# A change to a kernel

A Trainium2 kernel in Tile for eight cores. Each change is traced through the code before it is run; then its result is given, and at the end why.

## The inputs

From the reference program:

~~~python
kernel_name = 'mk_adaln_d1_jaxref_r4_884b7f'
~~~

The reference program's inputs, by name, type and shape, before any split over the cores:

~~~text
L0_attn_x: bfloat16 [2, 1024, 512]
L0_attn_Wq: bfloat16 [512, 2048]
L0_attn_Wk: bfloat16 [512, 512]
L0_attn_Wv: bfloat16 [512, 512]
L0_attn_Wo: bfloat16 [2048, 512]
L0_ffn_w_gate_up: bfloat16 [4096, 512]
L0_ffn_w_proj: bfloat16 [512, 2048]
L0_c: bfloat16 [2, 512]
L0_wmod: bfloat16 [512, 3072]
~~~

## The kernel

This version passes the check below.

~~~python
import ml_dtypes
import numpy as np
import concourse.bass as bass
import concourse.tile as tile
from concourse import mybir
BF = mybir.dt.bfloat16
F32 = mybir.dt.float32
AF = mybir.ActivationFunctionType
ALU = mybir.AluOpType
AX = mybir.AxisListType
EIGHT = ("core_a", "core_b", "hbm")
GROUPS = [list(range(8))]
S = 1024
def input_shard_spec():
    return {
        "L0_attn_x": (None, EIGHT, None),
        "L0_attn_Wq": (None, EIGHT),
        "L0_attn_Wk": (None, EIGHT),
        "L0_attn_Wv": (None, EIGHT),
        "L0_ffn_w_gate_up": (EIGHT, None),
        "L0_ffn_w_proj": (None, EIGHT),
        "L0_wmod": (None, EIGHT),
    }
def _tables():
    half = 32
    inv = 1.0 / 10000.0 ** (np.arange(half, dtype=np.float32) / half)
    ang = np.arange(S, dtype=np.float32)[:, None] * inv[None, :].astype(np.float32)
    cos = np.cos(ang).T
    sin = np.sin(ang).T
    c = np.tile(cos, (4, 1))
    s = np.concatenate([-sin, sin, -sin, sin], axis=0)
    ident = np.eye(128, dtype=np.float32)
    perm = ident[:, np.arange(128) ^ 32]
    cst = np.concatenate([ident, perm], axis=1)
    rope = np.concatenate([c, s], axis=1)
    return cst.astype(ml_dtypes.bfloat16), rope.astype(ml_dtypes.bfloat16)
class Steps:
    def __init__(self):
        self.now = 0
        self.due = []
    def later(self, delay, fn):
        self.due.append((self.now + delay, fn))
    def tick(self):
        self.now += 1
        run = [f for t, f in self.due if t <= self.now]
        self.due = [(t, f) for t, f in self.due if t > self.now]
        for f in run:
            f()
    def drain(self):
        while self.due:
            self.tick()
def kernel(tc, ins, outs):
    nc = tc.nc
    x, wq, wk, wv, wo = (ins["L0_attn_" + n] for n in ("x", "Wq", "Wk", "Wv", "Wo"))
    wgu, wpr, cin, wmod = (ins[n] for n in ("L0_ffn_w_gate_up", "L0_ffn_w_proj", "L0_c", "L0_wmod"))
    out = outs[0]
    cst_np, rope_np = _tables()
    cst_d = nc.inline_tensor(cst_np, name="cst_tab")
    rope_d = nc.inline_tensor(rope_np, name="rope_tab")
    V, A, G, T = nc.vector, nc.scalar, nc.gpsimd, nc.tensor
    SYNC = mybir.DependencyInfo(mybir.DependencyClass.Sync, mybir.DependencyReason.DATA)
    st = Steps()
    later = st.later
    with (
        tc.sbuf_pool(name="const", bufs=1) as cp,
        tc.sbuf_pool(name="work", bufs=2) as wp,
        tc.sbuf_pool(name="pw", bufs=4) as pw,
        tc.psum_pool(name="ps_o", bufs=2) as ps_o,
        tc.psum_pool(name="ps_g", bufs=2) as ps_g,
    ):
        s_cm = tc.psum_pool(name="ps_s", bufs=2)
        ps_s = s_cm.__enter__()
        def gbank(dt=F32, shape=(128, 512)):
            return ps_g.tile(list(shape), dt, name="g", tag="g")
        def ctile(shape, dt, name):
            return cp.tile(shape, dt, name=name)
        xs = [ctile([128, 512], BF, f"xs{b}") for b in range(2)]
        cst = ctile([128, 256], BF, "cst")
        c8 = ctile([8, 128], BF, "c8")
        wqkv = ctile([128, 4, 448], BF, "wqkv")
        rope = ctile([128, 2, S], BF, "rope")
        wo_sb = ctile([128, 16, 512], BF, "wo_sb")
        zmine = [ctile([128, 512], BF, f"zm{b}") for b in range(2)]
        zall = [ctile([128, 8, 512], BF, f"za{b}") for b in range(2)]
        mmine = ctile([128, 12], BF, "mmine")
        mall = ctile([128, 8, 12], BF, "mall")
        wg_a = ctile([128, 8, 4, 512], BF, "wg_a")
        wp_a = ctile([128, 8, 2, 512], BF, "wp_a")
        ot = [ctile([128, 8, 256], BF, f"ot{b}") for b in range(2)]
        at = [ctile([128, 8, 256], BF, f"at{b}") for b in range(2)]
        ones = ctile([128, 128], BF, "ones")
        okall = ctile([128, 8, 2], BF, "okall")
        tokall = ctile([128, 8, 4], BF, "tokall")
        neghalf = ctile([128, 1], F32, "neghalf")
        qT = [[ctile([128, 2, 512], BF, f"qT{b}{h}") for h in range(2)] for b in range(2)]
        kz = [[ctile([128, 2, 512], BF, f"kz{b}{h}") for h in range(2)] for b in range(2)]
        v1 = [[ctile([128, 4, 65], BF, f"v1{b}{h}") for h in range(2)] for b in range(2)]
        mod = ctile([128, 24, 2], F32, "mod")
        gbc = ctile([128, 2, 2, 512], BF, "gbc")
        wb = [ctile([128, 4, 448], BF, f"wb{b}") for b in range(2)]
        ident, perm = cst[:, 0:128], cst[:, 128:256]
        early_cm = tc.sbuf_pool(name="early", bufs=1)
        ep = early_cm.__enter__()
        wm = ep.tile([128, 4, 384], BF, name="wm")
        wg_in = ep.tile([128, 4, 512], BF, name="wg_in")
        wp_in = ctile([128, 4, 256], BF, "wp_in")
        wg_m = ep.tile([128, 4, 512], BF, name="wg_m")
        wp_m = ctile([128, 2, 512], BF, "wp_m")
        shared = [t[:] for t in (*zall, mall, wg_a, wp_a, okall, tokall, *at)]
        with (
            tc.manual_schedule(),
            tc.collective(replica_groups=GROUPS, shared_outs=shared, sems=19) as cc,
        ):
            sem = iter(cc.sems)
            def exchange(dst, src, block=False, **pat):
                s_ = next(sem)
                inc = cc.remote_dma_broadcast_einops(dst, src, remote_sem=s_, **pat)
                return cc.wait_inc(s_, inc, acquire=[dst], block_collective=block)
            nc.sync.dma_start(out=xs[0][:], in_=x[0])
            nc.scalar.dma_start(out=c8[:], in_=cin[:, :].rearrange("b (k p) -> (b k) p", p=128))
            nc.scalar.dma_start(out=cst[:, 0:128], in_=cst_d[:, 0:128])
            nc.sync.dma_start(out=wm[:], in_=wmod[:, :].rearrange("(k p) n -> p k n", p=128))
            nc.scalar.dma_start(out=wg_in[:], in_=wgu[:, :].rearrange("(t p) d -> p t d", p=128))
            nc.sync.dma_start(out=xs[1][:], in_=x[1])
            nc.sync.dma_start(out=wqkv[:, :, 0:256], in_=wq[:, :].rearrange("(k p) n -> p k n", p=128))
            nc.scalar.dma_start(out=wqkv[:, :, 256:320], in_=wk[:, :].rearrange("(k p) n -> p k n", p=128))
            nc.sync.dma_start(out=wqkv[:, :, 320:384], in_=wk[:, :].rearrange("(k p) n -> p k n", p=128))
            nc.scalar.dma_start(out=wqkv[:, :, 384:448], in_=wv[:, :].rearrange("(k p) n -> p k n", p=128))
            zero = ctile([128, 128], BF, "zero")
            V.memset(zero[:], 0.0)
            for b in range(2):
                for h in range(2):
                    V.memset(kz[b][h][64:128, 0, :], 0.0)
                    V.memset(kz[b][h][0:64, 1, :], 0.0)
            G.memset(neghalf[:], -0.5)
            G.memset(ones[:], 1.0)
            for b in range(2):
                for h in range(2):
                    G.memset(v1[b][h][:, :, 64:65], 1.0)
            sel = ctile([128, 2], BF, "sel")
            G.memset(sel[:], 0.0)
            G.memset(sel[0:64, 0:1], 1.0)
            G.memset(sel[64:128, 1:2], 1.0)
            def warm(n):
                w_ = ps_o.tile([128, 512], F32, name="warm", tag="o")
                for _ in range(n):
                    T.matmul(w_[:], lhsT=zero[:], rhs=zero[:].unsqueeze(1).broadcast_to([128, 4, 128]), start=True, stop=True)
            def rstd(var_ap, mul, eps, name):
                ve = wp.tile([128, 1], F32, name="ve_" + name, tag="ve")
                V.tensor_scalar(out=ve[:], in0=var_ap, scalar1=mul, scalar2=eps, op0=ALU.mult, op1=ALU.add)
                rs = wp.tile([128, 1], F32, name="rs_" + name, tag="rs")
                G.tensor_tensor(out=rs[:], in0=ve[:], in1=neghalf[:], op=ALU.pow)
                return rs
            def ln_stats(src, name):
                s6 = wp.tile([128, 6], F32, name="st_" + name, tag="st")
                V.bn_stats(out=s6[:], in_=src)
                mv = wp.tile([128, 2], F32, name="mv_" + name, tag="mv")
                V.bn_aggr(out=mv[:], in_=s6[:])
                return mv, rstd(mv[:, 1:2], 1.0, 1e-5, name)
            def ln_apply(src, dst, mv, rs):
                return V.tensor_scalar(out=dst, in0=src, scalar1=mv[:, 0:1], scalar2=rs[:], op0=ALU.subtract, op1=ALU.mult)
            def transpose4(src_chunks):
                pt = gbank(BF, (128, 4, 128))
                for i, s_ in enumerate(src_chunks):
                    T.transpose(pt[:, i, :], s_, ident)
                return pt
            v3 = lambda a: a.rearrange("p (g e) -> p g e", e=64)
            def quant(src, n, name, pool_):
                ng = n // 64
                sc = wp.tile([128, 4 * ng], F32, name="sc" + name, tag="sc")
                scb = ctile([128, 4 * ng], BF, "scb" + name)
                th = ctile([128, 4 * ng], F32, "th" + name)
                dst = pool_.tile([128, 4, n], BF, name="q" + name)
                ab = [pool_.tile([128, n], BF, name="ab" + name, tag="ab" + name, bufs=4) for t in range(4)]
                sg = [pool_.tile([128, n], BF, name="sg" + name, tag="sg" + name, bufs=4) for t in range(4)]
                def red(t0, t1):
                    V.tensor_reduce(out=sc[:, t0 * ng:t1 * ng], in_=src[:, t0:t1, :].rearrange("p t (g e) -> p (t g) e", e=64),
                                    axis=AX.X, op=ALU.add, apply_absolute_value=True)
                def scales():
                    V.tensor_scalar(out=scb[:], in0=sc[:], scalar1=1.0 / 64.0, scalar2=1e-8, op0=ALU.mult, op1=ALU.max)
                    V.tensor_scalar(out=th[:], in0=scb[:], scalar1=0.501953125, scalar2=None, op0=ALU.mult)
                def act(t):
                    A.activation(ab[t][:], src[:, t, :], AF.Abs)
                    A.activation(sg[t][:], src[:, t, :], AF.Sign)
                def pool(t):
                    bc = lambda a: a[:, t * ng:(t + 1) * ng].unsqueeze(2).broadcast_to([128, ng, 64])
                    G.tensor_tensor(out=v3(sg[t][:]), in0=v3(sg[t][:]), in1=bc(scb[:]), op=ALU.mult)
                    G.tensor_tensor(out=v3(ab[t][:]), in0=v3(ab[t][:]), in1=bc(th[:]), op=ALU.subtract)
                def fin(t):
                    V.scalar_tensor_tensor(out=dst[:, t, :], in0=ab[t][:], scalar=0.0, in1=sg[t][:], op0=ALU.is_gt, op1=ALU.mult)
                return red, scales, act, pool, fin, dst
            g_red, g_scales, g_act, g_pool, g_fin, qg = quant(wg_in, 512, "g", ep)
            def flip(q_, c, dst):
                pt = transpose4([q_[:, t, c * 128:(c + 1) * 128] for t in range(4)])
                later(1, lambda: A.copy(dst[:, c, :], pt[:].rearrange("p a b -> p (a b)")))
            zt = [wp.tile([128, 512], BF, name=f"z{b}", tag="z") for b in range(2)]
            warm(10)
            m0 = ln_stats(xs[0][:], "a0")
            ln_apply(xs[0][:], zt[0][:], *m0)
            cps = ps_o.tile([128, 8], BF, name="cps", tag="o")
            T.transpose(cps[:], c8[:], ident[0:8, 0:8])
            pt = transpose4([zt[0][:, i * 128:(i + 1) * 128] for i in range(4)])
            ct = ctile([128, 8], BF, "ct")
            V.tensor_copy(ct[:], cps[:])
            cth = ctile([128, 8], F32, "cth")
            A.activation(cth[:], ct[:], AF.Tanh, scale=0.5)
            V.tensor_copy(zmine[0][:], pt[:].rearrange("p a b -> p (a b)"))
            exchange(zall[0][:], zmine[0][:], repeat="R p f -> S p R f")
            cs1 = ctile([128, 8], F32, "cs1")
            V.scalar_tensor_tensor(out=cs1[:], in0=cth[:], scalar=1.0, in1=ct[:], op0=ALU.add, op1=ALU.mult)
            csil = ctile([128, 2, 4], BF, "csil")
            V.tensor_scalar(out=csil[:].rearrange("p b k -> p (b k)"), in0=cs1[:], scalar1=0.5, scalar2=None, op0=ALU.mult)
            warm(2)
            mps = ps_o.tile([128, 3, 2], F32, name="mps", tag="o")
            for i in range(3):
                for k in range(4):
                    T.matmul(mps[:, i, :], lhsT=wm[:, k, i * 128:(i + 1) * 128], rhs=csil[:, :, k], start=(k == 0), stop=(k == 3))
            mflat = mps[:].rearrange("p a b -> p (a b)")
            V.tensor_copy(mmine[:, 0:6], mflat)
            m_done = V.tensor_tensor(out=mmine[:, 6:12], in0=mflat, in1=mmine[:, 0:6], op=ALU.subtract)
            exchange(mall[:], mmine[:], repeat="R p f -> S p R f")
            m1 = ln_stats(xs[1][:], "a1")
            warm(13)
            g_red(0, 2)
            ln_apply(xs[1][:], zt[1][:], *m1)
            g_red(2, 4)
            pt1 = transpose4([zt[1][:, i * 128:(i + 1) * 128] for i in range(4)])
            for t in range(3):
                g_act(t)
            z1_done = A.copy(zmine[1][:], pt1[:].rearrange("p a b -> p (a b)"))
            warm(3)
            def after(dma, inst):
                tc.add_manual_dep(dma.ins, inst.ins.name, SYNC, reason="keep the DMA engines free for the exchange")
            after(nc.sync.dma_start(out=cst[:, 128:256], in_=cst_d[:, 128:256]), m_done)
            after(nc.sync.dma_start(out=rope[:], in_=rope_d[:, :].rearrange("p (t s) -> p t s", t=2)), m_done)
            after(nc.sync.dma_start(out=wp_in[:], in_=wpr[:, :].rearrange("(t p) h -> p t h", p=128)), m_done)
            exchange(zall[1][:], zmine[1][:], repeat="R p f -> S p R f")
            V.tensor_tensor(out=mod[:].rearrange("p (r i) b -> p r (i b)", i=3), in0=mall[:, :, 0:6], in1=mall[:, :, 6:12], op=ALU.add)
            sab = ctile([128, 4, 2], BF, "sab")
            V.tensor_copy(sab[:], mod[:, 0:4, :])
            cap = ctile([128, 4, 2], F32, "cap")
            V.tensor_scalar(out=cap[:], in0=mod[:, 4:8, :], scalar1=1.0, scalar2=None, op0=ALU.add)
            def scale_w(b):
                for k in range(4):
                    if k % 2 and b == 0:
                        A.activation(wb[b][:, k, :], wqkv[:, k, :], AF.Copy, scale=cap[:, k, b:b + 1])
                    else:
                        V.tensor_scalar(out=wb[b][:, k, :], in0=wqkv[:, k, :], scalar1=cap[:, k, b:b + 1], scalar2=None, op0=ALU.mult)
            scale_w(0)
            scale_w(1)
            g_scales()
            g_act(3)
            bps = ps_o.tile([128, 3, 2], F32, name="bps", tag="o")
            for m in range(3):
                for k in range(4):
                    T.matmul(bps[:, m, :], lhsT=wqkv[:, k, m * 128:(m + 1) * 128], rhs=sab[:, k, :], start=(k == 0), stop=(k == 3))
            qb = ctile([128, 3, 2], F32, "qb")
            V.tensor_copy(qb[:], bps[:])
            bvp = ps_o.tile([1, 2, 64], F32, name="bvp", tag="o")
            for b in range(2):
                for k in range(4):
                    T.matmul(bvp[:, b, :], lhsT=sab[:, k, b:b + 1], rhs=wqkv[:, k, 384:448], start=(k == 0), stop=(k == 3))
            bv = ctile([1, 2, 64], BF, "bv")
            V.tensor_copy(bv[:], bvp[:])
            cbp = ctile([128, 4, 2], F32, "cbp")
            gate = ctile([128, 2, 4, 2], F32, "gate")
            def gates():
                V.tensor_scalar(out=cbp[:], in0=mod[:, 16:20, :], scalar1=1.0, scalar2=None, op0=ALU.add)
                for gi, base in ((0, 8), (1, 20)):
                    src = mod[:, base:base + 4, :]
                    gs = wp.tile([128, 4, 2], F32, name=f"gs{gi}", tag="gs")
                    V.tensor_scalar(out=gs[:], in0=src, scalar1=0.0, scalar2=2.0, op0=ALU.is_ge, op1=ALU.mult)
                    ng_ = wp.tile([128, 4, 2], F32, name=f"gn{gi}", tag="gn")
                    V.tensor_scalar(out=ng_[:], in0=src, scalar1=-1.0, scalar2=None, op0=ALU.mult)
                    ga_ = wp.tile([128, 4, 2], F32, name=f"gab{gi}", tag="gab")
                    V.tensor_tensor(out=ga_[:], in0=ng_[:], in1=src, op=ALU.max)
                    V.tensor_scalar(out=ga_[:], in0=ga_[:], scalar1=0.25, scalar2=0.5 if gi else 1.0, op0=ALU.max, op1=ALU.mult)
                    V.scalar_tensor_tensor(out=gate[:, gi, :, :], in0=gs[:], scalar=-1.0, in1=ga_[:], op0=ALU.add, op1=ALU.mult)
            def gate_rows(b, gi):
                dg = wp.tile([128, 4, 128], BF, name="dg", tag="dg")
                for k in range(4):
                    V.tensor_scalar(out=dg[:, k, :], in0=ident, scalar1=gate[:, gi, k, b:b + 1], scalar2=None, op0=ALU.mult)
                def mm():
                    gp = gbank()
                    T.matmul(gp[:], lhsT=ones[:], rhs=dg[:].rearrange("p a b -> p (a b)"), start=True, stop=True)
                    later(1, lambda: A.copy(gbc[:, b, gi, :], gp[:]))
                later(1, mm)
            nm = [ctile([128, 6], BF, f"nm{b}") for b in range(2)]
            qk_scale = [ctile([128, 1], F32, f"qks{b}") for b in range(2)]
            ok = ctile([128, 2], BF, "ok")
            def norm_mm(b, m, half, sq):
                nps = gbank(F32, (128, 4, 2))
                for j in range(4):
                    T.matmul(nps[:, j, :], lhsT=sq[:, j * 128:(j + 1) * 128], rhs=sel[:], start=True, stop=True)
                V.tensor_reduce(out=nm[b][:, 2 * m + half:2 * m + half + 1], in_=nps[:].rearrange("p a b -> p (a b)"),
                                axis=AX.X, op=ALU.max)
            def norm_atoms(b):
                F = {}
                def a0():
                    n2 = wp.tile([128, 2], BF, name="n2", tag="n2")
                    V.tensor_reduce(out=n2[:, 0:1], in_=nm[b][:, 0:4], axis=AX.X, op=ALU.max)
                    V.tensor_reduce(out=n2[:, 1:2], in_=nm[b][:, 4:6], axis=AX.X, op=ALU.max)
                    F["n2"] = n2
                def a1():
                    tp = gbank(BF, (1, 2, 128))
                    for i in range(2):
                        T.transpose(tp[:, i, :], F["n2"][:, i:i + 1], ident)
                    F["tp"] = tp
                def a2():
                    m2 = wp.tile([1, 2], F32, name="m2", tag="m2")
                    V.tensor_reduce(out=m2[:], in_=F["tp"][:], axis=AX.X, op=ALU.max)
                    pr = wp.tile([1, 1], F32, name="npr", tag="npr")
                    V.tensor_tensor(out=pr[:], in0=m2[:, 0:1], in1=m2[:, 1:2], op=ALU.mult)
                    sc = wp.tile([1, 1], BF, name="nsc", tag="nsc")
                    V.tensor_scalar(out=sc[:], in0=pr[:], scalar1=64.0 * 3600.0, scalar2=0.125, op0=ALU.is_le, op1=ALU.mult)
                    F["sc"] = sc
                def a3():
                    bp = gbank(F32, (128, 1))
                    T.matmul(bp[:], lhsT=ones[0:1, :], rhs=F["sc"][:], start=True, stop=True)
                    F["bp"] = bp
                def a4():
                    V.tensor_copy(qk_scale[b][:], F["bp"][:])
                    V.tensor_copy(ok[:, b:b + 1], F["bp"][:])
                return [a0, a1, a2, a3, a4]
            def send_ok():
                exchange(okall[:], ok[:], repeat="R p f -> S p R f")
            def load_flag():
                lo = ctile([128, 1], F32, "lo")
                V.tensor_reduce(out=lo[:], in_=okall[:].rearrange("p r f -> p (r f)"), axis=AX.X, op=ALU.min)
                redo = ctile([128, 1], mybir.dt.int32, "redo")
                V.tensor_scalar(out=redo[:], in0=lo[:], scalar1=0.0, scalar2=None, op0=ALU.is_equal)
                return nc.values_load(redo[0:1, 0:1], min_val=0, max_val=1)
            def exact_attention(b, ps_t):
                sf = zall[0][:].rearrange("p r f -> p (r f)").bitcast(F32)[:, 0:1024]
                pf = zall[1][:].rearrange("p r f -> p (r f)")[:, 0:1024]
                ptf = zall[1][:].rearrange("p r f -> p (r f)")[:, 1024:2048]
                on = wp.tile([128, 4, 64], BF, name="onx", tag="on")
                mx = wp.tile([128, 2], F32, name="mx", tag="rc")
                for qi in range(8):
                    n = (qi + 1) * 128
                    for h in range(4):
                        hf, m = h % 2, h // 2
                        ps = slice(64 * hf, 64 * hf + 64)
                        for c in range(0, n, 512):
                            w = min(512, n - c)
                            s_ = ps_t.tile([128, 512], F32, name="sx", tag="t")
                            T.matmul(s_[:, 0:w], lhsT=qT[b][qi // 4][ps, m, qi % 4 * 128:qi % 4 * 128 + 128],
                                     rhs=kz[b][c // 512][ps, hf, 0:w], start=True, stop=True)
                            A.activation(sf[:, c:c + w], s_[:, 0:w], AF.Copy, scale=0.125)
                        G.affine_select(out=sf[:, n - 128:n], in_=sf[:, n - 128:n], pattern=[[-1, 128]], base=0, channel_multiplier=1,
                                        compare_op=ALU.is_ge, fill=-3.0e38)
                        V.tensor_reduce(out=mx[:, 0:1], in_=sf[:, 0:n], axis=AX.X, op=ALU.max)
                        V.tensor_scalar(out=sf[:, 0:n], in0=sf[:, 0:n], scalar1=mx[:, 0:1], scalar2=-1.0e4, op0=ALU.subtract, op1=ALU.max)
                        A.activation(pf[:, 0:n], sf[:, 0:n], AF.Exp)
                        pt = gbank(BF, (128, 8, 128))
                        for kb in range(qi + 1):
                            T.transpose(pt[:, kb, :], pf[:, kb * 128:(kb + 1) * 128], ident)
                        V.tensor_copy(ptf[:, 0:n], pt[:].rearrange("p a b -> p (a b)")[:, 0:n])
                        o = ps_o.tile([128, 65], F32, name="ox", tag="o")
                        for kb in range(qi + 1):
                            T.matmul(o[:], lhsT=ptf[:, kb * 128:(kb + 1) * 128], rhs=v1[b][kb // 4][:, kb % 4, :], start=(kb == 0), stop=(kb == qi))
                        V.reciprocal(out=mx[:, 1:2], in_=o[:, 64:65])
                        V.tensor_scalar(out=on[:, h, :], in0=o[:, 0:64], scalar1=mx[:, 1:2], scalar2=None, op0=ALU.mult)
                    pt = gbank(BF, (128, 8, 128))
                    for c in range(2):
                        T.transpose(pt[:, c, :], on[:, 2 * c:2 * c + 2, :].rearrange("p a b -> p (a b)"), ident)
                    V.tensor_copy(ot[b][:, qi, :], pt[:, 0:2, :].rearrange("p a b -> p (a b)"))
            def redo_exact(ps_t):
                tok = wp.tile([128, 4], BF, name="tok", tag="n2")
                for i, t in enumerate((zall[0], zall[1], at[0], at[1])):
                    V.memset(t[:], 0.0)
                    V.tensor_copy(tok[:, i:i + 1], t[:, 0, 0:1])
                exchange(tokall[:], tok[:], block=True, repeat="R p f -> S p R f")
                for b in range(2):
                    exact_attention(b, ps_t)
                    exchange(at[b][:], ot[b][:], rearrange="R p S f -> S p R f")
                for b in (1, 0):
                    fst[b].clear()
                    run(wo_atoms(b))
                    st.drain()
                    run(gu_atoms(b, ps_t, A))
                    st.drain()
                    p_, ss_ = proj_atoms(b)
                    run([lambda: (p_[0](), p_[2](), p_[1](), ss_(), p_[3]())])
                    st.drain()
            def qkv_atoms(b, half, on_act):
                za = zall[b]
                r0 = half * 4
                ts = slice(half * 512, half * 512 + 512)
                def qk(m):
                    pp = gbank()
                    for k in range(4):
                        T.matmul(pp[:], lhsT=wb[b][:, k, m * 128:(m + 1) * 128], rhs=za[:, r0:r0 + 4, k * 128:(k + 1) * 128],
                                 start=(k == 0), stop=(k == 3))
                    qs = wp.tile([128, 512], BF, name="qs", tag="qs")
                    t1 = wp.tile([128, 512], BF, name="t1", tag="t1")
                    t2 = wp.tile([128, 512], BF, name="t2", tag="t2")
                    nsq = wp.tile([128, 512], BF, name="nsq", tag="nsq")
                    def evac():
                        if on_act:
                            A.activation(qs[:], pp[:], AF.Identity, bias=qb[:, m, b:b + 1])
                        else:
                            V.tensor_scalar(out=qs[:], in0=pp[:], scalar1=qb[:, m, b:b + 1], scalar2=None, op0=ALU.add)
                        A.activation(nsq[:], pp[:], AF.Square, bias=qb[:, m, b:b + 1])
                        G.tensor_tensor(out=t1[:], in0=qs[:], in1=rope[:, 0, ts], op=ALU.mult)
                        later(1, rot)
                        later(2, lambda: norm_mm(b, m, half, nsq))
                    def rot():
                        pr = gbank()
                        T.matmul(pr[:], lhsT=perm, rhs=qs[:], start=True, stop=True)
                        V.tensor_tensor(out=t2[:], in0=pr[:], in1=rope[:, 1, ts], op=ALU.mult)
                        if m < 2:
                            V.tensor_tensor(out=qT[b][half][:, m, :], in0=t1[:], in1=t2[:], op=ALU.add)
                        else:
                            for hf in range(2):
                                ps = slice(64 * hf, 64 * hf + 64)
                                V.tensor_tensor(out=kz[b][half][ps, hf, :], in0=t1[ps, :], in1=t2[ps, :], op=ALU.add)
                    later(1, evac)
                def vv():
                    vp = gbank(F32, (128, 4, 64))
                    for j in range(4):
                        for k in range(4):
                            T.matmul(vp[:, j, :], lhsT=za[:, r0 + j, k * 128:(k + 1) * 128], rhs=wb[b][:, k, 384:448], start=(k == 0), stop=False)
                        T.matmul(vp[:, j, :], lhsT=ones[0:1, :], rhs=bv[:, b, :], start=False, stop=True)
                    later(1, lambda: V.tensor_copy(v1[b][half][:, :, 0:64], vp[:]))
                nop = lambda: None
                return [lambda: qk(2), nop, lambda: qk(0), nop, lambda: qk(1), nop, vv]
            t22 = [ot[h][:].rearrange("p a b -> p (a b)")[:, 0:512] for h in range(2)]
            def qkv_all(b):
                za = zall[b]
                units = [(2, 0), (2, 1), (0, 0), (0, 1), (1, 0), (1, 1)]
                sq = (qT[1][0], qT[1][1], ot[1][:].rearrange("p a b -> p (a b)")[:, 1024:2048].rearrange("p (a s) -> p a s", a=2))
                t2s = [ot[h][:].rearrange("p a b -> p (a b)")[:, 0:512] for h in range(2)]
                qs_, gate_ = {}, []
                def proj(i):
                    m, half = units[i]
                    pp = (ps_s if i % 2 == 0 else ps_o).tile([128, 512], F32, name="pp", tag="so"[i % 2])
                    for k in range(4):
                        T.matmul(pp[:], lhsT=wb[b][:, k, m * 128:(m + 1) * 128],
                                 rhs=za[:, 4 * half:4 * half + 4, k * 128:(k + 1) * 128], start=(k == 0), stop=(k == 3))
                    qs = qs_[i] = ep.tile([128, 512], BF, name="qs2", tag="qs2", bufs=5)
                    gate_.append(A.activation(qs[:], pp[:], AF.Identity, bias=qb[:, m, b:b + 1]))
                    if m < 2:
                        A.activation(sq[m][:, half, :], pp[:], AF.Square, bias=qb[:, m, b:b + 1])
                    else:
                        G.tensor_tensor(out=sq[m][:, half, :], in0=qs[:], in1=qs[:], op=ALU.mult)
                def rot(i):
                    m, half = units[i]
                    qs = qs_.pop(i)
                    pr = gbank()
                    T.matmul(pr[:], lhsT=perm, rhs=qs[:], start=True, stop=True)
                    t1, t2 = qT[b][half][:, m % 2, :], t2s[half]
                    ts = slice(half * 512, half * 512 + 512)
                    A.copy(t2, pr[:])
                    V.tensor_tensor(out=t1, in0=qs[:], in1=rope[:, 0, ts], op=ALU.mult)
                    V.tensor_tensor(out=t2, in0=t2, in1=rope[:, 1, ts], op=ALU.mult)
                    if m < 2:
                        V.tensor_tensor(out=t1, in0=t1, in1=t2, op=ALU.add)
                    else:
                        for hf in range(2):
                            ps = slice(64 * hf, 64 * hf + 64)
                            V.tensor_tensor(out=kz[b][half][ps, hf, :], in0=t1[ps], in1=t2[ps, :], op=ALU.add)
                def norms(m):
                    nps = gbank(F32, (128, 2, 4, 2))
                    for half in range(2):
                        for j in range(4):
                            T.matmul(nps[:, half, j, :], lhsT=sq[m][:, half, j * 128:(j + 1) * 128], rhs=sel[:], start=True, stop=True)
                    V.tensor_reduce(out=nm[b][:, 2 * m:2 * m + 2], in_=nps[:].rearrange("p h a b -> p h (a b)"), axis=AX.X, op=ALU.max)
                def vv(half):
                    vp = ps_o.tile([128, 4, 64], F32, name="vp", tag="o")
                    for j in range(4):
                        for k in range(4):
                            T.matmul(vp[:, j, :], lhsT=za[:, half * 4 + j, k * 128:(k + 1) * 128], rhs=wb[b][:, k, 384:448], start=(k == 0), stop=False)
                        T.matmul(vp[:, j, :], lhsT=ones[0:1, :], rhs=bv[:, b, :], start=False, stop=True)
                    A.copy(v1[b][half][:, :, 0:64], vp[:])
                for i in range(6):
                    proj(i)
                    if i:
                        rot(i - 1)
                vv(0)
                rot(5)
                vv(1)
                norms(2)
                norms(0)
                return (lambda: norms(1)), gate_[3]
            fst = [{} for _ in range(2)]
            def wo_atoms(b):
                F = fst[b]
                def mm(j0):
                    if j0 == 0:
                        F["wop"] = gbank()
                    for j in range(j0, j0 + 4):
                        T.matmul(F["wop"][:], lhsT=at[b][:, j // 2, (j % 2) * 128:(j % 2) * 128 + 128], rhs=wo_sb[:, j, :],
                                 start=(j == 0), stop=(j == 15))
                    if j0 == 12:
                        later(1, ln2)
                def ln2():
                    x1 = F["x1"] = lp.tile([128, 512], F32, name=f"x1{b}")
                    V.tensor_tensor(out=x1[:], in0=F["wop"][:], in1=gbc[:, b, 0, :], op=ALU.mult)
                    V.tensor_tensor(out=x1[:], in0=x1[:], in1=xs[b][:], op=ALU.add)
                    mv, rs = ln_stats(x1[:], f"f{b}")
                    def fin():
                        z2 = wp.tile([128, 512], BF, name="z2", tag="z")
                        ln_apply(x1[:], z2[:], mv, rs)
                        later(1, lambda: tr(z2))
                    later(1, fin)
                def tr(z2):
                    pt = transpose4([z2[:, i * 128:(i + 1) * 128] for i in range(4)])
                    h2 = F["h2"] = lp.tile([128, 4, 128], BF, name=f"h2{b}")
                    def ev():
                        for k in range(4):
                            V.tensor_scalar(out=h2[:, k, :], in0=pt[:, k, :], scalar1=cbp[:, k, b:b + 1],
                                            scalar2=mod[:, 12 + k, b:b + 1], op0=ALU.mult, op1=ALU.add)
                    later(1, ev)
                return [lambda j=j: mm(j) for j in (0, 4, 8, 12)]
            def gu_atoms(b, wide, sq_eng):
                F = fst[b]
                def half(pg, hc, i0):
                    for i in (i0, i0 + 1):
                        r, o_ = (hc + i) // 4, ((hc + i) % 4) * 128
                        for k in range(4):
                            T.matmul(pg[:, i, :], lhsT=wg_a[:, r, k, o_:o_ + 128], rhs=F["h2"][:, k, :], start=(k == 0), stop=(k == 3))
                def gate_done():
                    pg = F["pg"]
                    th = wp.tile([128, 4, 128], BF, name="th", tag="th")
                    u = F["u"] = wp.tile([128, 4, 128], BF, name="u", tag="u")
                    def a1():
                        A.activation(th[:], pg, AF.Tanh, scale=0.5)
                        later(1, lambda: V.scalar_tensor_tensor(out=u[:], in0=th[:], scalar=1.0, in1=pg, op0=ALU.add, op1=ALU.mult))
                    later(0 if wide else 1, a1)
                def up_done(j):
                    pu, u = F["pu"], F["u"]
                    if j == 0:
                        F["hh"] = lp.tile([128, 16, 128], BF, name=f"hh{b}", tag="hh")
                        F["sq"] = lp.tile([128, 16, 128], BF, name=f"sq{b}", tag="sq")
                    hh, sq = F["hh"], F["sq"]
                    js = slice(4 * j, 4 * j + 4)
                    def a1():
                        V.tensor_tensor(out=hh[:, js, :], in0=u[:], in1=pu, op=ALU.mult)
                        if sq_eng is A:
                            A.activation(sq[:, js, :], hh[:, js, :], AF.Square)
                        else:
                            G.tensor_tensor(out=sq[:, js, :], in0=hh[:, js, :], in1=hh[:, js, :], op=ALU.mult)
                    later(1, a1)
                def atom(j, w):
                    if w % 2 == 0:
                        t_ = wide.tile([128, 4, 128], F32, name="gu", tag="t") if wide else gbank(F32, (128, 4, 128))
                        F["pg" if w == 0 else "pu"] = t_[:]
                    if w < 2:
                        half(F["pg"], 4 * j, 2 * w)
                        if w == 1:
                            gate_done()
                    else:
                        half(F["pu"], 16 + 4 * j, 2 * (w - 2))
                        if w == 3:
                            up_done(j)
                return [lambda j=j, w=w: atom(j, w) for j in range(4) for w in range(4)]
            def zhalf(b, c):
                return zall[b][:].rearrange("p r f -> p (r f)").rearrange("p (c r f) -> p c r f", c=2, r=8)[:, c]
            def proj_atoms(b):
                F = fst[b]
                def mm(c, j0):
                    cs_ = slice(256 * c, 256 * c + 256)
                    if j0 == 0:
                        F["yp", c] = gbank(F32, (128, 256))
                    for j in range(j0, j0 + 8):
                        T.matmul(F["yp", c][:], lhsT=F["hh"][:, j, :], rhs=wp_a[:, j // 2, j % 2, cs_], start=(j == 0), stop=(j == 15))
                    if j0 == 8:
                        later(2, lambda: fin(c))
                def ss():
                    sp_ = ps_o.tile([128, 1], F32, name="sp", tag="o")
                    for j in range(16):
                        T.matmul(sp_[:], lhsT=F["sq"][:, j, :], rhs=ones[:, 0:1], start=(j == 0), stop=(j == 15))
                    def r():
                        F["rr"] = rstd(sp_[:], 1.0 / 8192.0, float(np.finfo(np.float32).eps), f"r{b}")
                    later(1, r)
                def fin(c):
                    cs_ = slice(256 * c, 256 * c + 256)
                    y1 = wp.tile([128, 256], F32, name="y1", tag="y1")
                    V.scalar_tensor_tensor(out=y1[:], in0=F["yp", c][:], scalar=F["rr"][:], in1=gbc[:, b, 1, cs_], op0=ALU.mult, op1=ALU.mult)
                    y = wp.tile([128, 256], BF, name="y", tag="y")
                    V.tensor_tensor(out=y[:], in0=y1[:], in1=F["x1"][:, cs_], op=ALU.add)
                    dst = zhalf(b, c)
                    exchange(dst, y[:], repeat="R p f -> S p R f")
                    nc.sync.dma_start(out=out[b].rearrange("(r p) f -> p r f", p=128)[:, :, cs_], in_=dst)
                return [lambda c=c, j=j: mm(c, j) for c in range(2) for j in (0, 8)], ss
            groups = []
            for b in range(2):
                for qi in range(8):
                    for g0 in range(0, qi + 1, 2):
                        groups.append((b, qi, g0, min(2, qi + 1 - g0)))
            stile, ptile, otile = {}, {}, {}
            def emit_s(i, keep_warm=0):
                b, qi, g0, n = groups[i]
                s_ = stile[i] = ps_s.tile([128, 2, 2, 2, 128], F32, name="s", tag="s")
                for _ in range(keep_warm):
                    T.matmul(s_[:, 0], lhsT=zero[:], rhs=zero[:].unsqueeze(1).broadcast_to([128, 4, 128]), start=True, stop=True)
                for kk in range(n):
                    kb = g0 + kk
                    ks = slice(kb % 4 * 128, kb % 4 * 128 + 128)
                    q_ = slice(qi % 4 * 128, qi % 4 * 128 + 128)
                    for hf in range(2):
                        T.matmul(s_[:, kk, hf, :, :], lhsT=kz[b][kb // 4][:, hf, ks], rhs=qT[b][qi // 4][:, :, q_], start=True, stop=True)
            def emit_exp(i):
                n = groups[i][3]
                p_ = ptile[i] = pw.tile([128, 2, 2, 2, 128], BF, name="p", tag="p")
                A.activation(p_[:, 0:n], stile.pop(i)[:, 0:n], AF.Exp, scale=qk_scale[groups[i][0]][:])
            def emit_mask(i):
                b, qi, g0, n = groups[i]
                if g0 + n == qi + 1:
                    pd = ptile[i][:, n - 1].rearrange("p a b c -> p (a b) c")
                    G.affine_select(out=pd, in_=pd, pattern=[[0, 4], [1, 128]], base=0, channel_multiplier=-1,
                                    compare_op=ALU.is_ge, fill=0.0)
            def emit_pv(i):
                b, qi, g0, n = groups[i]
                if g0 == 0:
                    otile[b, qi] = ps_o.tile([128, 4, 65], F32, name="o", tag="o")
                o, p_ = otile[b, qi], ptile.pop(i)
                for kk in range(n):
                    kb = g0 + kk
                    for h in range(4):
                        T.matmul(o[:, h, :], lhsT=p_[:, kk, h % 2, h // 2, :], rhs=v1[b][kb // 4][:, kb % 4, :],
                                 start=(kb == 0 and h == 0), stop=(kb == qi), skip_group_check=True)
                if g0 + n == qi + 1:
                    later(1, lambda: normalize(b, qi))
            def normalize(b, qi):
                o = otile.pop((b, qi))
                rc = wp.tile([128, 4], F32, name="rc", tag="rc")
                V.reciprocal(out=rc[:], in_=o[:, :, 64])
                on = wp.tile([128, 4, 64], BF, name="on", tag="on")
                V.tensor_tensor(out=on[:], in0=o[:, :, 0:64], in1=rc[:].unsqueeze(2).broadcast_to([128, 4, 64]), op=ALU.mult)
                def tr():
                    op = ps_o.tile([128, 2, 128], BF, name="op", tag="o")
                    for c in range(2):
                        T.transpose(op[:, c, :], on[:, 2 * c:2 * c + 2, :].rearrange("p a b -> p (a b)"), ident)
                    def ev():
                        V.tensor_copy(ot[b][:, qi, :], op[:].rearrange("p a b -> p (a b)"))
                        if qi == 7:
                            exchange(at[b][:], ot[b][:], rearrange="R p S f -> S p R f")
                    later(1, ev)
                later(1, tr)
            def run(atoms):
                for a in atoms:
                    st.tick()
                    a()
            norm1, wo_gate = qkv_all(0)
            for t in range(4):
                g_pool(t)
            p_red, p_scales, p_act, p_pool, p_fin, qp = quant(wp_in, 256, "p", cp)
            def send_g():
                exchange(wg_a[:], wg_m[:], repeat="R p c h -> S p R c h")
            def send_p():
                exchange(wp_a[:], wp_m[:], repeat="R p c h -> S p R c h")
            def p_start():
                p_red(0, 4)
                p_scales()
            def p_two(t):
                p_act(t)
                p_pool(t)
            for h in range(4):
                after(nc.sync.dma_start(out=wo_sb[:, 4 * h:4 * h + 4, :], in_=wo[512 * h:512 * (h + 1), :].rearrange("(j p) n -> p j n", p=128)), wo_gate)
            nb = len(groups) // 2
            seq0 = [[] for _ in range(nb)]
            seq1 = [[] for _ in range(nb)]
            def put(seq, at_, atoms, every=1):
                for k, a in enumerate(atoms):
                    seq[min(nb - 1, at_ + k // every)].append(a)
            put(seq0, 1, [lambda t=t: g_fin(t) for t in range(4)])
            put(seq0, 5, [lambda c=c: flip(qg, c, wg_m) for c in range(4)] + [lambda: None, send_g])
            put(seq0, 6, qkv_atoms(1, 1, True)[::2])
            put(seq0, 13, norm_atoms(1))
            put(seq1, 0, [gates] + [lambda b=b, gi=gi: gate_rows(b, gi) for gi in range(2) for b in range(2)])
            put(seq1, 0, [send_ok])
            put(seq1, 1, [p_start] + [lambda t=t: p_two(t) for t in range(4)])
            put(seq1, 6, [lambda t=t: p_fin(t) for t in range(4)], 2)
            put(seq1, 9, [lambda c=c: flip(qp, c, wp_m) for c in range(2)] + [lambda: None, send_p])
            h0 = qkv_atoms(1, 0, True)[::2]
            na = norm_atoms(0)
            h0[0]()
            norm1()
            na[0]()
            emit_s(0, 2)
            na[1]()
            na[2]()
            run([h0[1]])
            na[3]()
            na[4]()
            emit_s(1, 2)
            run([h0[2]])
            run([h0[3]])
            late = None
            for i in range(nb):
                if 1 < i + 1 < nb:
                    emit_s(i + 1, 2 if i < 4 else 0)
                emit_exp(i)
                st.tick()
                emit_mask(i)
                if i > 1:
                    emit_pv(i - 2)
                for a in seq0[i]:
                    a()
            emit_pv(nb - 2)
            emit_pv(nb - 1)
            st.drain()
            early_cm.__exit__(None, None, None)
            late_cm = tc.sbuf_pool(name="late", bufs=1, reuse_waits="tile")
            lp = late_cm.__enter__()
            gu0 = gu_atoms(0, None, G)
            put(seq1, 5, wo_atoms(0))
            put(seq1, 12, gu0[:8])
            emit_s(nb)
            for i in range(nb, 2 * nb):
                if i + 1 < 2 * nb:
                    emit_s(i + 1)
                emit_exp(i)
                st.tick()
                emit_mask(i)
                if i > nb + 1:
                    emit_pv(i - 2)
                for a in seq1[i - nb]:
                    a()
            emit_pv(2 * nb - 2)
            emit_pv(2 * nb - 1)
            run(gu0[8:])
            s_cm.__exit__(None, None, None)
            t_cm = tc.psum_pool(name="ps_t", bufs=4, reuse_waits="tile")
            ps_t = t_cm.__enter__()
            p0, ss0 = proj_atoms(0)
            run(wo_atoms(1))
            run([lambda: (ss0(), p0[0](), p0[1]()), lambda: (p0[2](), p0[3]())])
            st.drain()
            run(gu_atoms(1, ps_t, A))
            p1, ss1 = proj_atoms(1)
            st.drain()
            run([lambda: (p1[0](), p1[2](), p1[1](), ss1(), p1[3]())])
            st.drain()
            flag = load_flag()
            with tc.If(flag != 0, preferred_fallthrough_block=False):
                redo_exact(ps_t)
            t_cm.__exit__(None, None, None)
            late_cm.__exit__(None, None, None)
~~~

## The check

Each version is built for the chip and then run in the instruction-level simulator with its race detector on. The run must end, and the outputs must be finite and agree with the reference within bounds. A version can fail by a data race, a semaphore race, a deadlock, NaN or inf, wrong values, a read of memory that it has not written, or a refusal by the build. The simulator fills memory that was never written with NaN and refuses most reads of bytes that still belong to an earlier tile. Tile gives a tile its slot at its first write; tiles of one tag take their slots in the order in which the code first writes them, while other ready work may be reordered; a deadlock over slots is found when the kernel is built.

## Change 1, to the kernel above

~~~diff
--- before.py
+++ after.py
@@ -380,7 +380,7 @@
                     st.drain()
                     run(gu_atoms(b, ps_t, A))
                     st.drain()
-                    p_, ss_ = proj_atoms(b)
+                    p_, ss_ = proj_atoms(b, ps_t)
                     run([lambda: (p_[0](), p_[2](), p_[1](), ss_(), p_[3]())])
                     st.drain()
             def qkv_atoms(b, half, on_act):
@@ -557,16 +557,16 @@
                 return [lambda j=j, w=w: atom(j, w) for j in range(4) for w in range(4)]
             def zhalf(b, c):
                 return zall[b][:].rearrange("p r f -> p (r f)").rearrange("p (c r f) -> p c r f", c=2, r=8)[:, c]
-            def proj_atoms(b):
+            def proj_atoms(b, ps_t, delay=2):
                 F = fst[b]
                 def mm(c, j0):
                     cs_ = slice(256 * c, 256 * c + 256)
                     if j0 == 0:
-                        F["yp", c] = gbank(F32, (128, 256))
+                        F["yp", c] = ps_t.tile([128, 256], F32, name="yp", tag="t")
                     for j in range(j0, j0 + 8):
                         T.matmul(F["yp", c][:], lhsT=F["hh"][:, j, :], rhs=wp_a[:, j // 2, j % 2, cs_], start=(j == 0), stop=(j == 15))
                     if j0 == 8:
-                        later(2, lambda: fin(c))
+                        later(delay, lambda: fin(c))
                 def ss():
                     sp_ = ps_o.tile([128, 1], F32, name="sp", tag="o")
                     for j in range(16):
@@ -639,6 +639,10 @@
                             exchange(at[b][:], ot[b][:], rearrange="R p S f -> S p R f")
                     later(1, ev)
                 later(1, tr)
+            def spin(n):
+                w_ = gbank()
+                for _ in range(n):
+                    T.matmul(w_[:], lhsT=zero[:], rhs=zero[:].unsqueeze(1).broadcast_to([128, 4, 128]), start=True, stop=True)
             def run(atoms):
                 for a in atoms:
                     st.tick()
@@ -662,32 +666,37 @@
             nb = len(groups) // 2
             seq0 = [[] for _ in range(nb)]
             seq1 = [[] for _ in range(nb)]
+            h0 = qkv_atoms(1, 0, True)[::2]
+            na = norm_atoms(0)
             def put(seq, at_, atoms, every=1):
                 for k, a in enumerate(atoms):
                     seq[min(nb - 1, at_ + k // every)].append(a)
+            put(seq0, 0, h0[2:])
             put(seq0, 1, [lambda t=t: g_fin(t) for t in range(4)])
-            put(seq0, 5, [lambda c=c: flip(qg, c, wg_m) for c in range(4)] + [lambda: None, send_g])
-            put(seq0, 6, qkv_atoms(1, 1, True)[::2])
-            put(seq0, 13, norm_atoms(1))
+            for c, at_ in enumerate((6, 8, 10, 12)):
+                put(seq0, at_, [lambda c=c: flip(qg, c, wg_m)])
+            put(seq0, 14, [send_g])
+            h1 = qkv_atoms(1, 1, True)[::2]
+            for k, at_ in enumerate((5, 7, 9, 11)):
+                put(seq0, at_, h1[k:k + 1])
+            put(seq0, 14, norm_atoms(1))
             put(seq1, 0, [gates] + [lambda b=b, gi=gi: gate_rows(b, gi) for gi in range(2) for b in range(2)])
             put(seq1, 0, [send_ok])
             put(seq1, 1, [p_start] + [lambda t=t: p_two(t) for t in range(4)])
             put(seq1, 6, [lambda t=t: p_fin(t) for t in range(4)], 2)
             put(seq1, 9, [lambda c=c: flip(qp, c, wp_m) for c in range(2)] + [lambda: None, send_p])
-            h0 = qkv_atoms(1, 0, True)[::2]
-            na = norm_atoms(0)
+            spin(3)
             h0[0]()
             norm1()
             na[0]()
-            emit_s(0, 2)
+            spin(2)
             na[1]()
             na[2]()
-            run([h0[1]])
+            emit_s(0, 2)
             na[3]()
             na[4]()
+            run([h0[1]])
             emit_s(1, 2)
-            run([h0[2]])
-            run([h0[3]])
             late = None
             for i in range(nb):
                 if 1 < i + 1 < nb:
@@ -725,12 +734,20 @@
             s_cm.__exit__(None, None, None)
             t_cm = tc.psum_pool(name="ps_t", bufs=4, reuse_waits="tile")
             ps_t = t_cm.__enter__()
-            p0, ss0 = proj_atoms(0)
+            p0, ss0 = proj_atoms(0, ps_t, 4)
             run(wo_atoms(1))
-            run([lambda: (ss0(), p0[0](), p0[1]()), lambda: (p0[2](), p0[3]())])
-            st.drain()
+            st.tick()
+            p0[0]()
+            p0[1]()
+            ss0()
+            st.tick()
+            p0[2]()
+            spin(2)
+            st.tick()
+            p0[3]()
+            st.tick()
             run(gu_atoms(1, ps_t, A))
-            p1, ss1 = proj_atoms(1)
+            p1, ss1 = proj_atoms(1, ps_t)
             st.drain()
             run([lambda: (p1[0](), p1[2](), p1[1](), ss1(), p1[3]())])
             st.drain()
~~~

### Trace

1. The diff, hunk by hunk.
 - `redo_exact`: `proj_atoms(b, ps_t)`.
 - `proj_atoms`: `yp` moves from tag "g" (2 banks) to `ps_t` tag "t" (4 banks); `fin` gets a `delay`.
 - New `spin(n)`: a "g" tile written by n matmuls and never read.
 - Scheduling of `seq0`: `h0[2:]` goes to slots 0 and 1, flips to 6, 8, 10, 12, `h1` to 5, 7, 9, 11, `send_g` to 14, `norm_atoms(1)` from 14.
 - Prologue: two spins; `emit_s(0, 2)` after `na[2]`; `na[3]`, `na[4]` before `h0[1]`.
 - Tail: `p0` with delay 4, explicit ticks, no drain before `gu_atoms(1, ps_t, A)`.

2. PSUM space. `ps_o` has 2 banks and `ps_g` 2. An `s` tile is 2·2·2·128 fp32 = 4 KiB, so `ps_s` takes 4 banks. `ps_t` opens after `s_cm.__exit__` with 4 one-bank slots. `yp` is 256 fp32 = 1 KiB, under one bank, beside `gu` at 2 KiB. The total stays at 8 banks.

3. `spin` operands: `zero` [128,128] bf16 is stationary, its broadcast [128,4,128] is moving, and the output is [128,512] fp32 in one bank, 512 columns. `zero` is memset by `V.memset(zero[:], 0.0)` long before. The Trainium skill's PSUM page limits one matmul output to 512 fp32, which this meets. No reader exists, so the tile is released by its own writes.

4. Can the prologue deadlock on the two "g" slots? `spin(3)` takes one and is done. `h0[0]` = `qk(2)` takes slot X for `pp`; its reader `evac` is emitted only at the next tick. `norm1` takes Y and reduces at once. `spin(2)` takes Y. `na[1]` takes Y for `tp`, read in `na[2]`. `na[3]` takes Y for `bp`, read in `na[4]`. Only then does `run([h0[1]])` tick, emitting `evac` and freeing X. If slots rotated strictly, `spin(2)` would want X; but the slot comes from whichever is free, as in the scheduler's free pool. One slot suffices throughout.

5. Is `qk_scale[0]` written before use? `na[4]` has `V.tensor_copy(qk_scale[b][:], F["bp"][:])`, and `emit_exp(0)` follows in the loop. `emit_s(0)` needs only `kz[0]` and `qT[0]`, finished by `rot(5)`. The moved `emit_s` is sound.

6. Let the tick before `h0[1]` be N+1. It emits evac0, queueing rot0 at N+2 and norm0 at N+3; `h0[1]` queues evac1 at N+2.
 - i=0: tick N+2 runs rot0 (other slot; `pp1` live), then evac1. `h0[2]` then takes `pp2`.
 - i=1: tick N+3 runs norm0, rot1, evac2, in list order. norm0 and rot1 share the slot beside `pp2`, and each has its V reader emitted at once. evac2 is the third user of tags `qs`, `t1`, `nsq` with bufs=2: the first `nsq` is read by norm0, emitted just before; the first `qs` and `t1` were read by rot0. `h0[3]` then takes `vp`.
 - i=2: tick N+4 runs norm1 and rot2 beside `vp`, then the copy of `vp`.
 No slot waits on an instruction emitted later.

7. Middle trips. `qk(2)` at 5: evac at tick 6, rot at 7, norm at 8. `flip(0)` at 6 finds the other slot free, and its copy is at tick 7, beside rot's `pr`. `qk(0)` at 7 follows both readers. Tick 8: norm in the other slot, then evac; `flip(1)` at 8. The pattern repeats through `qk(1)` at 9 and `vv` at 11. Tick 12 runs the last norm and the `v1` copy, before `flip(3)` at 12. At most two "g" tiles are live, and never a third.

8. Are the consumers late enough? `flip(3)` queues its copy for tick 13, and `send_g` is at 14, so all four columns blocks of `wg_m` are written. `g_fin` runs at 1 to 4, before the first flip at 6. `norm_atoms(1)` runs at 14 to 18; nb = 1+1+2+2+3+3+4+4 = 20, so nothing is clamped. All six columns of `nm[1]` are written by tick 12. `wg_m` belongs to `early`, closed after the loop, and the send still precedes that.

9. Does an aliased buffer get overwritten early? `qkv_all` keeps squares in `qT[1][0]`, `qT[1][1]` and `ot[1]`. `norms(2)`, `norms(0)` and then `norm1()` read them; rot for half 0 writes `qT[1][0]` at tick N+3 or later, half 1 at tick 9. Reads are emitted first and Tile orders the writes behind them.

10. Tail, with T the tick count before `run(wo_atoms(1))`. Tick T+1 runs the last `up_done` of `gu0`, completing `hh0` and `sq0`. `wo` atoms run to T+4. T+5: ln2, then `p0[0]`, `p0[1]` (fin(0) due T+9), `ss0`. T+6: LN `fin`, then `r` sets `F["rr"]`; then `p0[2]`, `spin(2)`. T+7: `tr` sets `h2`; `p0[3]` (fin(1) due T+11). T+8: `ev` fills `h2`. T+9: fin(0), then the first `gu` atom reads `h2`. So `rr` and `h2` both exist before use. The tail spin's "g" slot does not wait on a later reader: `wop` was read by ln2 at T+5, and the last `gu0` pair by T+1.

11. Does "t" run out? yp0, yp1, pg0 (T+9), pu0 (T+11) fill four slots. pg1 comes at T+13; fin(0) was emitted at T+9 and fin(1) at T+11. The release of yp0 depends on V work whose inputs are earlier, so PE's wait ends.

12. Single-buffer `hh` and `sq`: `hh1` is first written at T+13 by V, after `p0[3]` and `ss0`, its predecessors' readers, were emitted at T+7 and T+5. The `rs` tag has 2 slots: LN's and `rr`; no third `rstd` starts before fin(1). PE groups: yp1's accumulation is interrupted by the spin and by `tr`'s transposes, both in other banks. The skill's PSUM page clears bits per bank, so the partial sum survives.

13. Exchanges: the count is unchanged, the program is the same on every core, and each y is sent before its wait. `p1` and the redo keep delay 2 with `r` at 1, so `rr` precedes `fin`.

14. Weighing: every moved item keeps writer before reader. The riskiest new access is `yp` held across `gu_atoms(1)` in tag "t"; `later(delay, lambda: fin(c))` with delay 4 emits both readers before pg1 asks for a slot. The forecast is a pass.

Verdict before the run: it passes the check (chance of passing: 88 in 100).

### Result

The version passed the check.

## Why change 1 passed

A near version deadlocked:

~~~text
concourse.bass_interp.DeadlockException: Deadlock detected!
Tile g_1894 (needed by I-1895, InstMatmult from kernel.py::645) is waiting for a slot of tag 'g' (without tag= or offset=, a tile's tag is its name) of pool 'ps_g' (bufs=2); all of that tag's slots are held by g_1845, g_1885.
If the tiles on a line above must be live at the same time, raise bufs= for their tag or give some of them another tag.
Core 0, ins I-1896, InstMatmult from kernel.py::645 deadlocked waiting for instruction I-1895, InstMatmult from kernel.py::645 to start in instruction I-1896
[cut]
~~~

From that version to this one:

~~~diff
--- before.py
+++ after.py
@@ -381,5 +381,5 @@
                     run(gu_atoms(b, ps_t, A))
                     st.drain()
-                    p_, ss_ = proj_atoms(b)
+                    p_, ss_ = proj_atoms(b, ps_t)
                     run([lambda: (p_[0](), p_[2](), p_[1](), ss_(), p_[3]())])
                     st.drain()
@@ -558,10 +558,10 @@
             def zhalf(b, c):
                 return zall[b][:].rearrange("p r f -> p (r f)").rearrange("p (c r f) -> p c r f", c=2, r=8)[:, c]
-            def proj_atoms(b, delay=2):
+            def proj_atoms(b, ps_t, delay=2):
                 F = fst[b]
                 def mm(c, j0):
                     cs_ = slice(256 * c, 256 * c + 256)
                     if j0 == 0:
-                        F["yp", c] = gbank(F32, (128, 256))
+                        F["yp", c] = ps_t.tile([128, 256], F32, name="yp", tag="t")
                     for j in range(j0, j0 + 8):
                         T.matmul(F["yp", c][:], lhsT=F["hh"][:, j, :], rhs=wp_a[:, j // 2, j % 2, cs_], start=(j == 0), stop=(j == 15))
@@ -735,5 +735,5 @@
             t_cm = tc.psum_pool(name="ps_t", bufs=4, reuse_waits="tile")
             ps_t = t_cm.__enter__()
-            p0, ss0 = proj_atoms(0, 4)
+            p0, ss0 = proj_atoms(0, ps_t, 4)
             run(wo_atoms(1))
             st.tick()
@@ -748,5 +748,5 @@
             st.tick()
             run(gu_atoms(1, ps_t, A))
-            p1, ss1 = proj_atoms(1)
+            p1, ss1 = proj_atoms(1, ps_t)
             st.drain()
             run([lambda: (p1[0](), p1[2](), p1[1](), ss1(), p1[3]())])
~~~

It holds because `proj_atoms` takes each `yp` accumulator from tag "t": `F["yp", c] = ps_t.tile([128, 256], F32, name="yp", tag="t")`, leaving both "g" banks to the tail's other tiles.

The near version took `yp` from `gbank`, with the same tail. There `p0[0]` fills one "g" slot and `p0[2]` the other; `spin(2)` then asks for a third, while `fin(0)`, first reader of the first, is due three ticks later (delay 4). The message says tag 'g' is full, held by g_1845 and g_1885, with g_1894 waiting. It gives the holders' numbers but not the code that makes them; the count does. From g_1845 come the sixteen matmuls of `p0[0]` and `p0[1]` (1846 to 1861), the `sp` tile and its sixteen matmuls (1862 to 1878), and six numbers at tick T+6 for `z2`, `ve`, `rs` and the instructions that write them (1879 to 1884). After g_1885 come the eight matmuls of `p0[2]`, 1886 to 1893, then the spin's tile and its matmuls I-1895 and I-1896. So the holders are the two `yp` tiles.

Delay alone does not close the cycle. Likely, `fin(0)` on VectorE stands behind `ev`, which needs the transposes of `tr`, and these follow the stuck spin on TensorE. The deciding rule comes from the message and code: a tag with `bufs=2` cannot serve a third tile whose predecessors' release lies behind it.

In "t" four slots suffice: `yp0`, `yp1`, `pg0`, `pu0`, and both `fin` calls are emitted (at T+9 and T+11) before `pg1` asks at T+13.

The trace in hindsight. The deciding steps are 10 and 11: step 10 finds the spin's "g" slot free because `wop` was read at T+5, and step 11 counts the four "t" slots with the `fin` calls emitted before `pg1`. Recounted, the ticks T+5 to T+13, the eight banks and nb = 20 all agree with the code. Step 4 infers from the scheduler's free pool which slot a tile takes; the prologue passing is consistent with that. The result settles the doubts over slots for the prologue, the loop and the tail. The near version's hang was found over slots and says nothing about the chip. Step 11 does not spell out the VectorE order that makes the near version's wait circular.

To carry over. When a filler tile or a longer delay is put between an accumulator's first write and its last reader, count the live tiles of each PSUM tag at that point, and, if they hold all of its slots, check whether the release of every one of them depends on work queued behind the new request.
